# A change to a kernel

A Trainium2 kernel in raw Bass. Each change is traced through the code before it is run; then its result is given, and at the end why.

## The inputs

From the reference program:

~~~python
kernel_name = 'mk_adaln_attn_ffn_d1_seqx_r8_8ddb86'
~~~

The reference program's inputs, by name, type and shape:

~~~text
x: float32 [4, 256, 256]
fside_BxSxS_0: float32 [4, 256, 256]
cond_512: float32 [4, 64]
L0_cond_w: float32 [256]
L0_cond_u: float32 [256]
L0_attn_W_in: float32 [256, 256]
L0_attn_b_in: float32 [256]
L0_attn_W_gate: float32 [256, 256]
L0_attn_b_gate: float32 [256]
L0_attn_forget_lambda: float32 [256]
L0_cond2_w: float32 [256]
L0_cond2_u: float32 [256]
L0_ffn_w_router: float32 [8, 256]
L0_ffn_wg: float32 [8, 640, 256]
L0_ffn_wu: float32 [8, 640, 256]
L0_ffn_wd: float32 [8, 256, 640]
L0_ffn_sg: float32 [2, 640, 256]
L0_ffn_su: float32 [2, 640, 256]
L0_ffn_sd: float32 [2, 256, 640]
~~~

## The kernel

This version passes the check below. Parts that the changes do not touch are left out, as marked.

~~~python
from contextlib import ExitStack
import numpy as np
import concourse.bass as bass
from concourse import mybir
ALU = mybir.AluOpType
ACT = mybir.ActivationFunctionType
F32 = mybir.dt.float32
I32 = mybir.dt.int32
U32 = mybir.dt.uint32
AX_X = mybir.AxisListType.X
P = 128
B, T, C = 4, 256, 256
TD = 64
E, NSH, I = 8, 2, 640
CC = C // P
NTOK = B * T
TT = NTOK // P
TB = T // P
IC = I // P
GU = 2 * I
WCOLS = CC * GU + IC * C
DOWN = CC * GU
NTILES = 2 * TT + E - 1
NPAD = NTILES + 1
SEG = T + 1
W1 = CC * SEG + 1
BEFORE_PROJECT = 6
BEFORE_BETA = 8
NPAR = 7 * CC
RES = 4
ROW = C + 4
LIM = 30.0
EXP_LIM = float(np.exp(np.float32(LIM)))
def build(nc, ctx, xT, fT_d, cond, params, winT, wgateT, wrT, wall, slots, out):
    def sem(name):
        return ctx.enter_context(nc.semaphore(name))
    s_const_in = sem("const_in")
    s_f0_in = sem("f0_in")
    s_frest_in = sem("frest_in")
    s_x0_in = sem("x0_in")
    s_xrest_in = sem("xrest_in")
    s_attnw_in = sem("attnw_in")
    s_shared_in = sem("shared_in")
# ... lines 44 to 58 left out
    s_par3 = sem("par3")
    s_cond_s = sem("cond_s")
    s_cond_t = sem("cond_t")
    s_decay_f = sem("decay_f")
    s_sc_ok = sem("sc_ok")
    s_df = sem("df")
# ... lines 65 to 78 left out
    s_eu1 = sem("eu1")
    s_euv0 = sem("euv0")
    s_euv1 = sem("euv1")
    s_d0 = sem("d0")
    s_d1 = sem("d1")
    s_sc0 = sem("sc0")
    s_sc1 = sem("sc1")
    s_fb0 = sem("fb0")
    s_fb1 = sem("fb1")
    s_sum0 = sem("sum0")
    s_sum1 = sem("sum1")
    s_den0 = sem("den0")
    s_den1 = sem("den1")
    s_th0 = sem("th0")
    s_th1 = sem("th1")
    s_z0 = sem("z0")
    s_z1 = sem("z1")
    s_gate_r = sem("gate_r")
    s_gate_i = sem("gate_i")
    s_thr = sem("thr")
    s_thi = sem("thi")
    s_al = sem("al")
    s_sq = sem("sq")
    s_om = sem("om")
    s_beta = sem("beta")
    s_xb0 = sem("xb0")
    s_xb = sem("xb")
    s_h = sem("h")
    s_x1 = sem("x1")
    s_x2t = sem("x2t")
    s_lgt = sem("lgt")
# ... lines 110 to 159 left out
    def sb(name, shape, dt=F32):
        return ctx.enter_context(nc.sbuf_tensor("sb_" + name, shape, dt))
    WE = sb("weights", [P, E + NSH, WCOLS])
    Z1 = sb("z_first", [P, CC, T])
    X1T = sb("x1_t", [P, CC, T])
    X2T = sb("x2_t", [P, CC, T])
    XR = sb("x2_rows", [P, TT, ROW])
    IDENT2 = sb("ident_twice", [P, P])
    BASE = sb("base_rows", [P, TB, C])
    ACTS = sb("shared_act", [P, NSH, IC, T])
    TG = sb("tanh_gate", [P, 2, T])
    TGG = sb("gate_times_tanh", [P, 2, T])
    WIN = sb("w_in", [P, 2, CC, C])
    WR = sb("w_router", [P, CC, E])
    IDENT = sb("ident", [P, P])
    TRI = sb("tri", [P, P])
    ONES = sb("ones", [P, T])
    ZROW = sb("zero_row", [P, ROW])
    COND = sb("cond", [P, B, TD])
    PAR = sb("params", [P, 96])
    XS = sb("slot_rows", [P, 2, ROW])
    XST = sb("slot_x_t", [P, 2, CC, P])
    WT = sb("slot_weight", [P, NPAD])
    WM = sb("slot_weight_tmp", [P, NPAD])
    TK = sb("slot_token", [P, NPAD])
    TI = sb("slot_token_idx", [P, 2], U32)
    LG = sb("neg_logits", [P, TT, E])
    SC = sb("scores", [P, TT, E])
    MX = sb("top8", [P, TT, E])
    IX = sb("top8_idx", [P, TT, E], U32)
    IXF = sb("top2_idx", [P, 2, TT])
    OH = sb("onehot", [P, 2, TT, E])
    SEL = sb("chosen", [P, TT, E])
    TOT = sb("tile_totals", [P, E, TT])
    INC = sb("running_totals", [P, E, TT])
    POS = sb("positions", [P, E, TT])
    CMP = sb("compare", [P, NPAD, E])
    NT = sb("tiles_of_expert", [P, E])
    CT = sb("tiles_up_to", [P, E])
    ST = sb("first_slot", [P, E])
    SLF = sb("slot_f", [P, 2 * TT])
    SLI = sb("slot_idx", [P, 2 * TT], U32)
    EJF = sb("tile_expert", [P, NPAD])
    EJI = sb("tile_expert_i", [P, NPAD], I32)
    WS = sb("weight_sum", [P, TT])
    IOE = sb("iota_e", [P, TT, E])
    IO128 = sb("iota_128", [P, E, E])
    IOJ = sb("iota_tiles", [P, NPAD, E])
    MASK = sb("scan_mask", [P, E, TT])
    col = {}
    at = 0
    for name, n in (("w", 4), ("u", 4), ("bias", 4), ("lam", 2), ("hb", 4), ("ew", 4), ("dec0", 4),
                    ("sc", 2), ("lt", 2), ("ls", 2), ("ls2", 2), ("lp", 2), ("la", 2), ("lq", 2), ("lm", 2),
                    ("ct", 4), ("ctt", 4), ("df", 4), ("os", 4), ("op", 4), ("dec", 16), ("eps", 1), ("one", 1)):
        col[name] = (at, n)
        at += n
    assert at <= 96
    def par(name, i=0, n=None):
        a, k = col[name]
        return PAR[:, a + i:a + i + (k if n is None else n)]
    late = WE[:, RES:E, :].rearrange("p e n -> p (e n)")
    used = [0]
    def carve(region, at, n):
        a = at[0]
        at[0] += n
        return region[:, a:a + n]
    EK = carve(late, used, 2 * W1).rearrange("p (k w) -> p k w", k=2)
    EU = [carve(late, used, 2 * CC * T).rearrange("p (k n) -> p k n", k=2) for _ in range(2)]
    D = [carve(late, used, W1) for _ in range(2)]
    SF = carve(late, used, 2 * W1).rearrange("p (k w) -> p k w", k=2)
    SBK = carve(late, used, 2 * W1).rearrange("p (k w) -> p k w", k=2)
    TH = carve(late, used, CC * T)
    THR = carve(late, used, CC * T)
    THI = carve(late, used, CC * T)
    AL = carve(late, used, W1)
    XB = carve(late, used, W1)
    H = carve(late, used, W1)
    BT = THR
    assert used[0] <= (E - 1 - RES) * WCOLS
    XA = carve(late, used, CC * NTOK).rearrange("p (c n) -> p c n", c=CC)
    FA = carve(late, used, CC * NTOK).rearrange("p (c n) -> p c n", c=CC)
    assert used[0] <= (E - RES) * WCOLS
    used2 = [0]
    dead = WE[:, E, :]
    SG = carve(dead, used2, I)
    GA = carve(dead, used2, I)
    GAT = carve(dead, used2, I)
    YB = carve(dead, used2, 2 * C).rearrange("p (b n) -> p b n", b=2)
    def data(w1):
        return w1[:, 1:W1].rearrange("p (c t) -> p c t", c=CC)[:, :, 0:T]
    def two(a):
        return a.rearrange("p (c t) -> p c t", c=CC)
    PS = ctx.enter_context(nc.psum_tensor("ps", [P, 8, 512], F32))
    flat = PS[:, :, :].rearrange("p b n -> p (b n)")
# ... lines 254 to 257 left out
    LOGC = TB * E
    CUMC, TOTC = 64, 64 + TT * E
    block = ctx.enter_context(nc.Block())
    @block.sync
    def _(sp):
        rows = "(c p) n -> p c n"
        fv, xv = fT_d.rearrange(rows, p=P), xT.rearrange(rows, p=P)
        sp.dma_start(FA[:, :, 0:T], fv[:, :, 0:T]).then_inc(s_f0_in, 16)
        sp.dma_start(XA[:, :, 0:T], xv[:, :, 0:T]).then_inc(s_x0_in, 16)
        sp.dma_start(WIN[:, 0, :, :], winT.rearrange(rows, p=P)).then_inc(s_attnw_in, 16)
        sp.dma_start(WIN[:, 1, :, :], wgateT.rearrange(rows, p=P)).then_inc(s_attnw_in, 16)
        sp.dma_start(WR[:, :, :], wrT.rearrange(rows, p=P)).then_inc(s_attnw_in, 16)
        sp.dma_start(FA[:, :, T:], fv[:, :, T:]).then_inc(s_frest_in, 16)
        sp.dma_start(XA[:, :, T:], xv[:, :, T:]).then_inc(s_xrest_in, 16)
        for j in range(NSH):
            sp.dma_start(WE[:, E + j, :], wall[E + j]).then_inc(s_shared_in, 16)
        sp.wait_ge(s_zrow, 2)
        slot_v = slots.rearrange("(j p) c -> p j c", p=P)
        sp.dma_start(slot_v, ZROW[:, :].unsqueeze(1).to_broadcast([P, NPAD, ROW])).then_inc(s_slots_init, 16)
        sp.dma_start(out[NTOK:NTOK + P, :], ZROW[:, 0:C]).then_inc(s_out_stored, 16)
        for e in range(RES):
            sp.dma_start(WE[:, e, :], wall[e]).then_inc(s_early_in, 16)
        out_v = out[0:NTOK, :].rearrange("(b t p) c -> p b t c", b=B, p=P)
        with sp.Fori(1, B - 1) as n:
            sp.wait_ge(s_base, n)
            sp.dma_start(out_v[:, bass.ds(n - 1, 1), :, :], BASE[:, :, :].unsqueeze(1)).then_inc(s_out_stored, 16)
        sp.wait_ge(s_x1, B)
        sp.dma_start(WE[:, E - 1, :], wall[E - 1]).then_inc(s_late_in, 16)
        sp.wait_ge(s_z1, B)
        for e in range(RES, E - 1):
            sp.dma_start(WE[:, e, :], wall[e]).then_inc(s_late_in, 16)
        sp.wait_ge(s_base, B - 1)
        sp.dma_start(out_v[:, B - 2, :, :], BASE[:, :, :]).then_inc(s_out_stored, 16)
        sp.wait_ge(s_rows_done, 16 * 2 * TT)
        tiles = slots.rearrange("(j p) c -> p j c", p=P)
        xs = (s_xs_a, s_xs_b)
        for t in range(2):
            sp.dma_start(XS[:, t, :], tiles[:, t, :]).then_inc(xs[t], 16)
        sp.wait_ge(s_base, B)
        sp.dma_start(out_v[:, B - 1, :, :], BASE[:, :, :]).then_inc(s_out_stored, 16)
        with sp.Fori(1, NPAD // 2) as h:
            for p in range(2):
                t = sp.snap(2 * h + p)
                sp.wait_ge(s_xt_done, t - 1)
                sp.wait_ge(s_w_done, t - 1)
                sp.dma_start(XS[:, p:p + 1, :], tiles[:, bass.ds(t, 1), :]).then_inc(xs[p], 16)
    @block.gpsimd
    def _(pool):
# ... lines 306 to 309 left out
        g.memset(IDENT2[:, :], 0.0).then_inc(s_consts, 1)
        pool.wait_ge(s_consts, 4)
        g.affine_select(out=IDENT[:, :], in_=IDENT[:, :], compare_op=ALU.not_equal, fill=1.0, base=0,
                        pattern=[[-1, P]], channel_multiplier=1).then_inc(s_ident_ok, 1)
        g.affine_select(out=IDENT2[:, :], in_=IDENT2[:, :], compare_op=ALU.not_equal, fill=2.0, base=0,
                        pattern=[[-1, P]], channel_multiplier=1).then_inc(s_ident_ok, 1)
        g.affine_select(out=TRI[:, :], in_=TRI[:, :], compare_op=ALU.is_ge, fill=0.0, base=0,
                        pattern=[[1, P]], channel_multiplier=-1).then_inc(s_tri0, 1)
        exact = dict(allow_small_or_imprecise_dtypes=True)
        g.iota(ZROW[:, ROW - 1:ROW], [[0, 1]], base=NTOK, channel_multiplier=1, **exact).then_inc(s_zrow, 2)
        g.iota(XR[:, :, ROW - 1], [[P, TT]], base=0, channel_multiplier=1, **exact).then_inc(s_tokc, 1)
# ... lines 321 to 323 left out
        g.memset(MASK[:, :, :], 1.0).then_inc(s_seps, 1)
        pool.wait_ge(s_seps, 1)
        g.memset(MASK[:, :, 0:1], 0.0).then_inc(s_tri1, 1)
        pool.wait_ge(s_par3, 2)
        g.tensor_tensor(par("ls"), par("ls"), par("lt"), ALU.mult).then_inc(s_par3, 1)
        pool.wait_ge(s_par3, 3)
        g.tensor_tensor(par("ls2"), par("ls"), par("ls"), ALU.mult).then_inc(s_par3, 1)
        pool.wait_ge(s_par3, 4)
        g.tensor_scalar(par("lp"), par("ls2"), 1.0 / 17, 1.0 / 15, ALU.mult, ALU.add).then_inc(s_par3, 1)
        step = 5
        for k in (13, 11, 9, 7, 5, 3, 1):
            pool.wait_ge(s_par3, step)
            g.tensor_tensor(par("lp"), par("lp"), par("ls2"), ALU.mult).then_inc(s_par3, 1)
            pool.wait_ge(s_par3, step + 1)
            g.tensor_scalar(par("lp"), par("lp"), 1.0 / k, None, ALU.add).then_inc(s_par3, 1)
            step += 2
        pool.wait_ge(s_par3, step)
        g.tensor_tensor(par("lp"), par("lp"), par("ls"), ALU.mult).then_inc(s_par3, 1)
        pool.wait_ge(s_par3, step + 1)
        g.tensor_scalar(par("lp"), par("lp"), -8.0, None, ALU.mult).then_inc(s_par3, 1)
        g.tensor_scalar(par("lm"), par("lam"), 0.0, -4.0, ALU.max, ALU.mult).then_inc(s_par3, 1)
        pool.wait_ge(s_par3, step + 3)
        g.tensor_tensor(par("sc"), par("lp"), par("lm"), ALU.add).then_inc(s_sc_ok, 1)
        pool.wait_ge(s_sl_done, 1)
        pool.wait_ge(s_xrc, 1)
        pool.wait_ge(s_xr, B)
        pool.wait_ge(s_slots_init, 16)
        for k in range(2):
            for tt in range(TT):
                j = k * TT + tt
                g.indirect_dma_start(slots, bass.IndirectOffsetOnAxis(SLI[:, j:j + 1], axis=0),
                                     XR[:, tt, :], None).then_inc(s_rows_done, 16)
        def accumulate(t, p, first=False):
            pool.wait_ge(s_y_done, t + 1)
            if not first:
                pool.wait_ge(s_acc, 16 * t)
            pool.sem_inc(s_turn, 1)
            pool.wait_ge(s_out_stored, 16 * (B + 1))
            g.indirect_dma_start(out, bass.IndirectOffsetOnAxis(TI[:, p:p + 1], axis=0), YB[:, p, :],
                                 None, compute_op=ALU.add).then_inc(s_acc, 16)
        accumulate(0, 0, first=True)
        with pool.Fori(0, NTILES // 2) as h:
            for k in range(2):
                accumulate(2 * h + (1 + k), (1 + k) % 2)
        pool.wait_ge(s_acc, 16 * NTILES)
    def tokens(tile, n):
        return tile[:, :, n * T:(n + 1) * T] if isinstance(n, int) else tile[:, :, bass.ds(n * T, T)]
    def first(n):
        return isinstance(n, int) and n == 0
    def column(name, n, i=0):
        a, _ = col[name]
        return PAR[:, a + i + n:a + i + n + 1] if isinstance(n, int) else PAR[:, bass.ds(n + (a + i), 1)]
    @block.scalar
    def _(act):
        a = nc.scalar
        act.dma_start(PAR[:, 0:NPAR], params).then_inc(s_const_in, 16)
        act.dma_start(COND[:, :, :], cond.partition_broadcast(P)).then_inc(s_const_in, 16)
        def keys(n, n1):
            act.wait_ge(s_kmin, n1)
            a.activation(data(EK[:, 0, :]), data(EK[:, 1, :]), ACT.Exp).then_inc(s_ek, 1)
        def decays(n, n1, L):
            for cc in range(CC):
                last = a.activation(D[L][:, 1 + cc * SEG:1 + cc * SEG + T], ONES[:, :], ACT.Copy,
                                    scale=column("dec", n, (L * CC + cc) * B))
            last.then_inc((s_d0, s_d1)[L], 1)
        def exp_uk(n, n1, L):
            for cc in range(CC):
                last = a.activation(EU[L][:, 0, cc * T:(cc + 1) * T], tokens(FA, n)[:, cc, :], ACT.Exp,
                                    bias=par("u", L * CC + cc, 1))
            last.then_inc((s_eu0, s_eu1)[L], 1)
        def next_keys(n, n1):
            n2 = n + 2 if isinstance(n, int) else act.snap(n + 2)
            keys(n1, n2)
            decays(n1, n2, 0)
            exp_uk(n1, n2, 0)
        def tanh_x(n, n1):
            if first(n):
                act.wait_ge(s_x0_in, 16)
            else:
                act.wait_ge(s_xrest_in, 16)
            a.activation(two(TH), tokens(XA, n), ACT.Tanh, scale=0.5).then_inc(s_th0, 1)
        def invert(n, n1, L):
            act.wait_ge((s_den0, s_den1)[L], n1)
            if L == 1:
                act.wait_ge(s_xb0, n1)
            a.activation(Z1[:, :, :], two(EU[L][:, 0, :]), ACT.Ln).then_inc((s_ln0, s_ln1)[L], 1)
            act.wait_ge((s_ln0, s_ln1)[L], n)
            a.activation(Z1[:, :, :], Z1[:, :, :], ACT.Exp, scale=-1.0).then_inc((s_rc0, s_rc1)[L], 1)
        def gates(n, n1):
            act.wait_ge(s_gate_r, n1)
# ... lines 414 to 423 left out
            for cc in range(CC):
                last = a.activation(THI[:, cc * T:(cc + 1) * T], psI[:, cc * T:(cc + 1) * T], ACT.Tanh,
                                    scale=0.5, bias=par("hb", cc, 1))
            last.then_inc(s_thi, 1)
            act.wait_ge(s_al, n1)
            a.activation(two(BT), data(AL), ACT.Square).then_inc(s_sq, 1)
            act.wait_ge(s_sq, n1)
            a.activation(BT, BT, ACT.Identity, scale=-1.0, bias=par("one")).then_inc(s_om, 1)
        def beta(n, n1):
            act.wait_ge(s_om, n1)
            a.activation(BT, BT, ACT.Sqrt, bias=par("eps")).then_inc(s_beta, 1)
        def tanh_x1(n, n1):
            act.wait_ge(s_x1, n1)
            a.activation(two(TH), X1T[:, :, :], ACT.Tanh, scale=0.5).then_inc(s_th1, 1)
        def rows(n, n1):
            act.wait_ge(s_x2t, n1)
            dst = XR[:, 2 * n:2 * n + 2, 0:C] if isinstance(n, int) else XR[:, bass.ds(2 * n, 2), 0:C]
            a.copy(dst, psR.rearrange("p (t c) -> p t c", t=TB)).then_inc(s_xr, 1)
        def base_rows(m, m1):
            act.wait_ge(s_down_done, m1)
            act.wait_ge(s_out_stored, 16 * m1)
            a.activation(BASE[:, :, :].rearrange("p t c -> p (t c)"), psB, ACT.Copy,
                         scale=0.5).then_inc(s_base, 1)
        def tanh_gate(m, c):
            act.wait_ge(s_gu_done, m * (NSH * IC) + (c + 1))
            if c >= 2:
                act.wait_ge(s_act_done, m * (NSH * IC) + (c - 1))
            a.activation(TG[:, c % 2, :], PS[:, c % 4, 0:T], ACT.Tanh, scale=0.5).then_inc(s_tg_done, 1)
        act.wait_ge(s_const_in, 32)
        a.activation(par("ew"), par("w"), ACT.Exp).then_inc(s_par0, 1)
        act.wait_ge(s_par0, 1)
        a.activation(par("dec0"), par("ew"), ACT.Exp, scale=-1.0).then_inc(s_par1, 1)
        keys(0, 1)
        act.wait_ge(s_cond_s, 1)
        a.activation(par("ctt"), par("ct"), ACT.Tanh, scale=0.5).then_inc(s_cond_t, 1)
        act.wait_ge(s_thr_lam, 1)
        a.activation(par("lt"), par("la"), ACT.Exp, scale=-1.0).then_inc(s_par2, 1)
        act.wait_ge(s_decay_f, 1)
        act.wait_ge(s_ones_ok, 1)
        decays(0, 1, 0)
        exp_uk(0, 1, 0)
        decays(0, 1, 1)
        exp_uk(0, 1, 1)
        tanh_x(0, 1)
        act.wait_ge(s_sc_ok, 1)
        gates(0, 1)
        beta(0, 1)
        tanh_x1(0, 1)
        next_keys(0, 1)
        def batch(n, n1, m, last):
            rows(m, n)
# ... lines 475 to 489 left out
            if last:
                act.wait_ge(s_lg, B)
                a.activation(SC[:, :, :], LG[:, :, :], ACT.Exp).then_inc(s_r_e, 1)
            else:
                next_keys(n, n1)
            base_rows(m, n)
        with act.Fori(1, B - 1) as n:
            n1 = act.snap(n + 1)
            batch(n, n1, act.snap(n - 1), False)
        batch(B - 1, B, B - 2, True)
        rows(B - 1, B)
        for c in range(NSH * IC):
            tanh_gate(B - 1, c)
        def slot_x(t, p):
            act.wait_ge(s_xt_done, t + 1)
            act.wait_ge(s_at_done, t - 1)
            act.wait_ge(s_up_done, t - 1)
            a.copy(XST[:, p, :, :].rearrange("p c n -> p (c n)"), psX).then_inc(s_xst_done, 1)
        def silu(t, p, first):
            act.wait_ge(s_gate_done, t + 1)
            if not first:
                act.wait_ge(s_ga_done, t)
            a.activation(SG, psGU[p][:, 0:I], ACT.Silu).then_inc(s_sg_done, 1)
        def act_t(t):
            act.wait_ge(s_at_done, t + 1)
            a.copy(GAT, psA).then_inc(s_att_done, 1)
# ... lines 516 to 518 left out
        base_rows(B - 1, B)
        silu(0, 0, True)
        with act.Fori(0, NTILES // 2) as h:
            for k in range(2):
# ... lines 523 to 525 left out
                slot_x(t + 1, 1 - p)
                silu(t, p, False)
        act_t(NTILES - 1)
    @block.vector
    def _(dve):
        v = nc.vector
        for row in (EK[:, 0, :], EK[:, 1, :], D[0], D[1], AL, XB):
            v.memset(row[:, 0:W1:SEG], 0.0)
        v.memset(par("eps"), 1e-6)
        v.memset(par("one"), 1.0)
        v.memset(ONES[:, :], 1.0).then_inc(s_ones_ok, 1)
        def key_min(n, n1):
            dve.wait_ge(s_f0_in if first(n) else s_frest_in, 16)
            v.tensor_scalar(data(EK[:, 1, :]), tokens(FA, n), LIM, None, ALU.min).then_inc(s_kmin, 1)
        key_min(0, 1)
        dve.wait_ge(s_const_in, 32)
        v.scalar_tensor_tensor(par("la"), par("lam"), -1.0, par("lam"), ALU.mult, ALU.max).then_inc(s_thr_lam, 1)
        v.tensor_reduce(par("ct"), COND[:, :, :], AX_X, ALU.add).then_inc(s_cond_s, 1)
        v.tensor_scalar(par("hb"), par("bias"), 0.5, None, ALU.mult)
        dve.wait_ge(s_cond_t, 1)
        v.tensor_scalar(par("df"), par("ctt"), 0.25, 0.75, ALU.mult, ALU.add).then_inc(s_df, 1)
        v.tensor_scalar(par("os"), par("ctt"), -0.05, -0.45, ALU.mult, ALU.add)
        v.tensor_scalar(par("op"), par("ctt"), 0.05, 0.45, ALU.mult, ALU.add)
        dve.wait_ge(s_df, 1)
        dve.wait_ge(s_par1, 1)
        for lc in range(2 * CC):
            last = v.tensor_scalar(par("dec", lc * B, B), par("df"), par("dec0", lc, 1), None, ALU.mult)
        last.then_inc(s_decay_f, 1)
        dve.wait_ge(s_par2, 1)
        v.tensor_scalar(par("lq"), par("lt"), 2.0, None, ALU.add).then_inc(s_par3, 1)
        dve.wait_ge(s_par3, 1)
        v.reciprocal(par("ls"), par("lq")).then_inc(s_par3, 1)
        def keys(n, n1):
            dve.wait_ge(s_ek, n1)
            v.tensor_tensor(data(EK[:, 1, :]), data(EK[:, 0, :]), tokens(FA, n), ALU.mult).then_inc(s_ekv, 1)
        def euk_v(n, n1, L):
            dve.wait_ge((s_eu0, s_eu1)[L], n1)
            v.scalar_tensor_tensor(two(EU[L][:, 1, :]), two(EU[L][:, 0, :]), EXP_LIM, tokens(FA, n), ALU.min,
                                   ALU.mult).then_inc((s_euv0, s_euv1)[L], 1)
        def scans(n, n1, L, back):
            if not back:
                dve.wait_ge((s_d0, s_d1)[L], n1)
                dve.wait_ge(s_ekv, n1)
            for k in range(2):
                if back:
                    last = v.tensor_tensor_scan(SBK[:, k, ::-1], D[L][:, ::-1], EK[:, k, ::-1], 0.0,
                                                ALU.mult, ALU.add)
                else:
                    last = v.tensor_tensor_scan(SF[:, k, :], D[L], EK[:, k, :], 0.0, ALU.mult, ALU.add)
            if back:
                last.then_inc((s_sc0, s_sc1)[L], 1)
        def sums(n, n1, L):
            dve.wait_ge((s_sc0, s_sc1)[L], n1)
            for cc in range(CC):
                a0 = 1 + cc * SEG
                last = v.scalar_tensor_tensor(SF[:, :, a0:a0 + T], SBK[:, :, a0 + 1:a0 + 1 + T], D[L][:, a0:a0 + 1],
                                              SF[:, :, a0:a0 + T], ALU.mult, ALU.add)
            last.then_inc((s_fb0, s_fb1)[L], 1)
            dve.wait_ge((s_fb0, s_fb1)[L], n1)
            dve.wait_ge((s_euv0, s_euv1)[L], n1)
            v.scalar_tensor_tensor(two(EU[L][:, 0, :]), two(EU[L][:, 0, :]), EXP_LIM, data(SF[:, 0, :]), ALU.min,
                                   ALU.add).then_inc((s_sum0, s_sum1)[L], 1)
            v.tensor_tensor(two(EU[L][:, 1, :]), data(SF[:, 1, :]), two(EU[L][:, 1, :]),
                            ALU.add).then_inc((s_sum0, s_sum1)[L], 1)
            dve.wait_ge((s_sum0, s_sum1)[L], 2 * n + 1)
            v.tensor_scalar(EU[L][:, 0, :], EU[L][:, 0, :], 1e-8, None, ALU.max).then_inc((s_den0, s_den1)[L], 1)
        def gated(n, n1, L, dst, between=()):
            dve.wait_ge((s_rc0, s_rc1)[L], n1)
            dve.wait_ge((s_den0, s_den1)[L], n1)
            v.tensor_tensor(two(EU[L][:, 0, :]), two(EU[L][:, 0, :]), Z1[:, :, :],
                            ALU.mult).then_inc((s_t0, s_t1)[L], 1)
            dve.wait_ge((s_sum0, s_sum1)[L], 2 * n1)
            v.scalar_tensor_tensor(two(EU[L][:, 1, :]), two(EU[L][:, 1, :]), column("os", n), Z1[:, :, :],
                                   ALU.mult, ALU.mult).then_inc((s_nr0, s_nr1)[L], 1)
            for step in between[0:1]:
                step()
            dve.wait_ge((s_t0, s_t1)[L], n)
            dve.wait_ge((s_nr0, s_nr1)[L], n1)
            v.scalar_tensor_tensor(EU[L][:, 1, :], EU[L][:, 0, :], -2.0, EU[L][:, 1, :], ALU.add,
                                   ALU.mult).then_inc((s_zp0, s_zp1)[L], 1)
            for step in between[1:2]:
                step()
            for step in between[2:3]:
                step()
            dve.wait_ge((s_th0, s_th1)[L], n1)
            dve.wait_ge((s_zp0, s_zp1)[L], n)
            if L == 1:
                dve.wait_ge(s_gu_done, n * (NSH * IC))
            v.scalar_tensor_tensor(dst[:, :, :], two(TH), 1.0, two(EU[L][:, 1, :]), ALU.add,
                                   ALU.mult).then_inc((s_z0, s_z1)[L], 1)
        def attention(n, n1):
            dve.wait_ge(s_thi, n1)
            v.scalar_tensor_tensor(data(XB), two(THI), 1.0, Z1[:, :, :], ALU.add, ALU.mult).then_inc(s_xb0, 1)
            dve.wait_ge(s_xb0, n1)
            dve.wait_ge(s_beta, n1)
            v.scalar_tensor_tensor(data(XB), data(XB), 0.5, two(BT), ALU.mult, ALU.mult).then_inc(s_xb, 1)
            dve.wait_ge(s_xb, n1)
            v.tensor_tensor_scan(H, AL, XB, 0.0, ALU.mult, ALU.add).then_inc(s_h, 1)
            dve.wait_ge(s_h, n1)
            dve.wait_ge(s_x0_in if first(n) else s_xrest_in, 16)
            v.tensor_tensor(X1T[:, :, :], tokens(XA, n), data(H), ALU.add).then_inc(s_x1, 1)
        def neg_logits(n, n1):
            dve.wait_ge(s_lgt, n1)
            dst = LG[:, 2 * n:2 * n + 2, :] if isinstance(n, int) else LG[:, bass.ds(2 * n, 2), :]
            v.tensor_scalar(dst, psL[:, 0:LOGC].rearrange("p (t e) -> p t e", t=TB), -1.0, 88.0, ALU.mult,
                            ALU.min).then_inc(s_lg, 1)
        def shared_mul(m, c):
            dve.wait_ge(s_tg_done, m * (NSH * IC) + (c + 1))
            v.scalar_tensor_tensor(TGG[:, c % 2, :], TG[:, c % 2, :], 1.0, PS[:, c % 4, 0:T], ALU.add,
                                   ALU.mult).then_inc(s_tgg_done, 1)
        def shared_out(m, c):
            j, ic = divmod(c, IC)
            dve.wait_ge(s_tgg_done, m * (NSH * IC) + (c + 1))
            v.tensor_tensor(ACTS[:, j, ic, :], TGG[:, c % 2, :], PS[:, c % 4, T:2 * T],
                            ALU.mult).then_inc(s_act_done, 1)
        def shared_act(m, c):
            shared_mul(m, c)
            shared_out(m, c)
        def divided(L, dst):
            dve.wait_ge((s_den0, s_den1)[L], 1)
            v.reciprocal(dst[:, :, :], two(EU[L][:, 0, :])).then_inc((s_rc0, s_rc1)[L], 1)
            dve.wait_ge((s_rc0, s_rc1)[L], 1)
            dve.wait_ge((s_sum0, s_sum1)[L], 2)
            v.scalar_tensor_tensor(two(EU[L][:, 1, :]), two(EU[L][:, 1, :]), column("op", 0), dst[:, :, :],
                                   ALU.mult, ALU.mult).then_inc((s_nr0, s_nr1)[L], 1)
        def sigmoid_times(L, dst):
            dve.wait_ge((s_th0, s_th1)[L], 1)
            dve.wait_ge((s_nr0, s_nr1)[L], 1)
            v.scalar_tensor_tensor(dst[:, :, :], two(TH), 1.0, two(EU[L][:, 1, :]), ALU.add,
                                   ALU.mult).then_inc((s_z0, s_z1)[L], 1)
        def first_front():
            keys(0, 1)
            scans(0, 1, 0, False)
            scans(0, 1, 0, True)
            euk_v(0, 1, 0)
            sums(0, 1, 0)
            divided(0, Z1)
            sigmoid_times(0, Z1)
            scans(0, 1, 1, False)
            scans(0, 1, 1, True)
            euk_v(0, 1, 1)
            sums(0, 1, 1)
            divided(1, X2T)
            attention(0, 1)
            sigmoid_times(1, X2T)
        def front(n, n1, m):
            keys(n, n1)
            scans(n, n1, 0, False)
            scans(n, n1, 0, True)
            neg_logits(m, n)
            euk_v(n, n1, 0)
            sums(n, n1, 0)
            shared_act(m, 0)
            euk_v(n, n1, 1)
            gated(n, n1, 0, Z1, (lambda: shared_mul(m, 1), lambda: shared_out(m, 1)))
            scans(n, n1, 1, False)
            shared_act(m, 2)
            shared_act(m, 3)
            scans(n, n1, 1, True)
            shared_act(m, 4)
            shared_act(m, 5)
            sums(n, n1, 1)
            shared_act(m, 6)
            attention(n, n1)
            shared_act(m, 7)
            gated(n, n1, 1, X2T, (lambda: shared_mul(m, 8), lambda: shared_out(m, 8),
                                  lambda: shared_mul(m, 9)))
            shared_out(m, 9)
# ... lines 694 to 701 left out
        M = B - 1
        fl = "p t e -> p (t e)"
        dve.wait_ge(s_r_e, 1)
        v.tensor_scalar(SC[:, :, :], SC[:, :, :], 1.0, None, ALU.add).then_inc(s_r_e1, 1)
        dve.wait_ge(s_r_e1, 1)
        v.reciprocal(SC[:, :, :].rearrange(fl), SC[:, :, :].rearrange(fl)).then_inc(s_r_s, 1)
# ... lines 708 to 747 left out
        dve.wait_ge(s_r_cmp, 1)
        v.tensor_reduce(NT[:, :], CMP[:, 0:E, :], AX_X, ALU.add).then_inc(s_r_red, 1)
        dve.wait_ge(s_r_red, 1)
        v.tensor_tensor_scan(CT[:, :], ONES[:, 0:E], NT[:, :], 0.0, ALU.mult, ALU.add).then_inc(s_r_ct, 1)
# ... lines 752 to 763 left out
        dve.wait_ge(s_r_oh, 2)
        v.tensor_reduce(SLF[:, :], OH[:, :, :, :].rearrange("p k t e -> p (k t) e"), AX_X, ALU.add).then_inc(s_r_slot, 1)
        dve.wait_ge(s_r_slot, 2)
        v.tensor_copy(SLI[:, :], SLF[:, :]).then_inc(s_sl_done, 1)
        v.tensor_tensor(CMP[:, :, :], IOJ[:, :, :], CT[:, :].unsqueeze(1).to_broadcast([P, NPAD, E]),
                        ALU.is_ge).then_inc(s_r_ej, 1)
        dve.wait_ge(s_r_ej, 1)
        v.tensor_reduce(EJF[:, :], CMP[:, :, :], AX_X, ALU.add).then_inc(s_r_ejr, 1)
        dve.wait_ge(s_r_ejr, 1)
        v.tensor_scalar(EJF[:, :], EJF[:, :], float(E - 1), None, ALU.min).then_inc(s_r_ejm, 1)
        dve.wait_ge(s_r_ejm, 1)
        v.tensor_copy(EJI[:, :], EJF[:, :]).then_inc(s_ej_done, 1)
# ... lines 776 to 778 left out
        def weights(t, p, loads):
            dve.wait_ge(xs[p], loads)
            c1 = (slice(t, t + 1) if isinstance(t, int) else bass.ds(t, 1))
            v.tensor_scalar(WM[:, c1], XS[:, p, C:C + 1], EJF[:, c1], XS[:, p, C + 2:C + 3], ALU.is_equal,
                            ALU.mult).then_inc(s_w0_done, 1)
            v.tensor_copy(TK[:, c1], XS[:, p, C + 3:C + 4])
            dve.wait_ge(s_w0_done, t + 1)
            v.tensor_tensor(WT[:, c1], WM[:, c1], XS[:, p, C + 1:C + 2], ALU.add).then_inc(s_w_done, 1)
        def gate_up(t, p, first):
            dve.wait_ge(s_sg_done, t + 1)
            dve.wait_ge(s_up_done, t + 1)
            if not first:
                dve.wait_ge(s_at_done, t)
            v.tensor_tensor(GA, SG, psGU[p][:, I:2 * I], ALU.mult).then_inc(s_ga_done, 1)
        def weighted(t, p, wait_acc):
            dve.wait_ge(s_dn_done, t + 1)
            if wait_acc:
                dve.wait_ge(s_acc, 16 * (t - 1))
            c1 = (slice(t, t + 1) if isinstance(t, int) else bass.ds(t, 1))
            v.tensor_scalar(YB[:, p, :], psGU[p][:, GU:GU + C], WT[:, c1], None, ALU.mult)
            v.tensor_copy(TI[:, p:p + 1], TK[:, c1]).then_inc(s_y_done, 1)
        weights(0, 0, 16)
        gate_up(0, 0, True)
        for t in (1, 2):
            weights(t, t % 2, 16 * (t // 2 + 1))
# ... lines 804 to 814 left out
    def _(pe):
        mm = nc.tensor.matmul
        def project(n, n1):
            pe.wait_ge(s_z0, n1)
            if first(n):
                pe.wait_ge(s_attnw_in, 48)
            else:
                pe.wait_ge(s_xr, n)
            for g, ps, done in ((1, psR, s_gate_r), (0, psI, s_gate_i)):
                for ec in range(CC):
                    for dc in range(CC):
                        last = mm(ps[:, ec * T:(ec + 1) * T], WIN[:, g, dc, ec * P:(ec + 1) * P], Z1[:, dc, :],
                                  start=(dc == 0), stop=(dc == CC - 1))
                last.then_inc(done, 1)
        def to_rows(n, n1):
            pe.wait_ge(s_z1, n1)
            pe.wait_ge(s_thi, n1)
            for tt in range(TB):
                for cc in range(CC):
# ... lines 834 to 843 left out
        def x1_rows(n):
            if not first(n):
                pe.wait_ge(s_base, n)
            for tt in range(TB):
                for cc in range(CC):
                    mm(psB[:, tt * C + cc * P:tt * C + (cc + 1) * P], X1T[:, cc, tt * P:(tt + 1) * P],
                       IDENT2[:, :], start=(tt + cc == 0), stop=False)
        def shared_gate_up(m, chunks):
            for c in chunks:
                j, ic = divmod(c, IC)
                if c >= 4:
                    pe.wait_ge(s_act_done, m * (NSH * IC) + (c - 3))
                for g in range(2):
                    for hc in range(CC):
                        a0 = hc * GU + g * I + ic * P
                        last = mm(PS[:, c % 4, g * T:(g + 1) * T], WE[:, E + j, a0:a0 + P], X2T[:, hc, :],
                                  start=(hc == 0), stop=(hc == CC - 1))
                last.then_inc(s_gu_done, 1)
        def shared_down(m, experts, tiles=range(TB)):
            for j in experts:
                for tt in tiles:
                    for ic in range(IC):
                        if tt == 0:
                            pe.wait_ge(s_act_done, m * (NSH * IC) + (j * IC + ic + 1))
                        a0 = DOWN + ic * C
                        last = mm(psB[:, tt * C:(tt + 1) * C], ACTS[:, j, ic, tt * P:(tt + 1) * P],
                                  WE[:, E + j, a0:a0 + C], start=False,
                                  stop=(j + tt + ic == NSH + TB + IC - 3))
            if j + tt == NSH + TB - 2:
                last.then_inc(s_down_done, 1)
# ... lines 874 to 878 left out
        def batch(n, n1, m):
            shared_gate_up(m, range(BEFORE_PROJECT))
            project(n, n1)
            shared_gate_up(m, range(BEFORE_PROJECT, NSH * IC))
# ... lines 883 to 898 left out
        sel = SEL[:, :, :].rearrange("p t e -> p e t")
        mm(psL[:, CUMC:CUMC + TT * E], TRI[:, :], sel, start=True, stop=True)
        mm(psL[:, TOTC:TOTC + TT * E], ONES[:, 0:P], sel, start=True, stop=True).then_inc(s_r_cnt, 1)
        x1_rows(B - 1)
        shared_gate_up(B - 1, range(1, NSH * IC))
# ... lines 904 to 914 left out
        def expert(t):
            c1 = (slice(t, t + 1) if isinstance(t, int) else bass.ds(t, 1))
            return pe.value_load(EJI[0:1, c1], min_val=0, max_val=E - 1)
        def slot_x(t, p, loads):
            pe.wait_ge(xs[p], loads)
            pe.wait_ge(s_xst_done, t)
            for cc in range(CC):
                last = nc.tensor.transpose(psX[:, cc * P:(cc + 1) * P], XS[:, p, cc * P:(cc + 1) * P], IDENT[:, :])
            last.then_inc(s_xt_done, 1)
# ... lines 924 to 936 left out
        def act_t(t):
            pe.wait_ge(s_ga_done, t + 1)
            for ic in range(IC):
                last = nc.tensor.transpose(psA[:, ic * P:(ic + 1) * P], GA[:, ic * P:(ic + 1) * P], IDENT[:, :])
            last.then_inc(s_at_done, 1)
        def down(t, p):
            e = expert(t)
            pe.wait_ge(s_att_done, t + 1)
            for ic in range(IC):
                last = mm(psGU[p][:, GU:GU + C], GAT[:, ic * P:(ic + 1) * P],
                          wflat[:, bass.ds(e * WCOLS + (DOWN + ic * C), C)], start=(ic == 0), stop=(ic == IC - 1))
            last.then_inc(s_dn_done, 1)
        pe.wait_ge(s_act_done, B * NSH * IC)
        gate_up(0, 0, False)
        pe.wait_ge(s_base, B)
        pe.wait_ge(s_xst_done, 2)
# ... lines 953 to 957 left out
        with pe.Fori(1, NTILES // 2) as h:
            for k in range(2):
# ... lines 960 to 962 left out
                act_t(t - 1)
                gate_up(t, p, True)
                down(t - 1, 1 - p)
        act_t(NTILES - 1)
        down(NTILES - 1, (NTILES - 1) % 2)
def kernel(x, fside_BxSxS_0, cond_512, L0_cond_w, L0_cond_u, L0_attn_W_in, L0_attn_b_in, L0_attn_W_gate,
           L0_attn_b_gate, L0_attn_forget_lambda, L0_cond2_w, L0_cond2_u, L0_ffn_w_router, L0_ffn_wg,
           L0_ffn_wu, L0_ffn_wd, L0_ffn_sg, L0_ffn_su, L0_ffn_sd):
    import concourse.bacc as bacc
    from concourse.bass_utils import run_bass_kernel_spmd
    def arr(a):
        return np.ascontiguousarray(np.asarray(a))
    def columns(*vectors):
        return arr(np.concatenate([arr(v).reshape(CC, P).T for v in vectors], axis=1))
    def weights(g, u, d):
        g, u, d = arr(g), arr(u), arr(d)
        n = g.shape[0]
        gu = np.concatenate([g.transpose(0, 2, 1), u.transpose(0, 2, 1)], axis=2)
        gu = gu.reshape(n, CC, P, GU).transpose(0, 2, 1, 3).reshape(n, P, CC * GU)
        dn = d.transpose(0, 2, 1).reshape(n, IC, P, C).transpose(0, 2, 1, 3).reshape(n, P, IC * C)
        return np.concatenate([gu, dn], axis=2)
    arrays = {
        "xT": arr(arr(x).reshape(NTOK, C).T),
        "fT": arr(arr(fside_BxSxS_0).reshape(NTOK, C).T),
        "cond": arr(cond_512),
        "params": columns(L0_cond_w, L0_cond2_w, L0_cond_u, L0_cond2_u, L0_attn_b_in, L0_attn_b_gate,
                          L0_attn_forget_lambda),
        "winT": arr(arr(L0_attn_W_in).T),
        "wgateT": arr(arr(L0_attn_W_gate).T),
        "wrT": arr(arr(L0_ffn_w_router).T),
        "wall": arr(np.concatenate([weights(L0_ffn_wg, L0_ffn_wu, L0_ffn_wd),
                                    weights(L0_ffn_sg, L0_ffn_su, L0_ffn_sd)], axis=0)),
    }
    nc = bacc.Bacc("TRN2", target_bir_lowering=False, num_devices=1)
    args = {k: nc.dram_tensor(k, a.shape, mybir.dt.from_np(a.dtype), kind="ExternalInput").ap()
            for k, a in arrays.items()}
    slots = nc.dram_tensor("slots", [NPAD * P, ROW], F32, kind="Internal").ap()
    out = nc.dram_tensor("out", [NTOK + P, C], F32, kind="ExternalOutput").ap()
    with ExitStack() as ctx:
        build(nc, ctx, args["xT"], args["fT"], args["cond"], args["params"], args["winT"], args["wgateT"],
              args["wrT"], args["wall"], slots, out)
    r = run_bass_kernel_spmd(nc, [arrays], core_ids=[0])
    return r.results[0]["out"][0:NTOK].reshape(B, T, C)
~~~

## The check

Each version is built for the chip and then run in the instruction-level simulator with its race detector on. The run must end, and the outputs must be finite and agree with the reference within bounds. A version can fail by a data race, a semaphore race, a deadlock, NaN or inf, wrong values, a read of memory that it has not written, or a refusal by the build. The simulator fills memory that was never written with NaN and refuses most reads of bytes that still belong to an earlier tile.

## Change 1, to the kernel above

~~~diff
--- before.py
+++ after.py
@@ -31,7 +31,7 @@
 ROW = C + 4
 LIM = 30.0
 EXP_LIM = float(np.exp(np.float32(LIM)))
-def build(nc, ctx, xT, fT_d, cond, params, winT, wgateT, wrT, wall, slots, out):
+def build(nc, ctx, xT, fT_d, params, winT, wgateT, wrT, wall, slots, out):
     def sem(name):
         return ctx.enter_context(nc.semaphore(name))
     s_const_in = sem("const_in")
@@ -87,6 +87,8 @@
     s_fb1 = sem("fb1")
     s_sum0 = sem("sum0")
     s_sum1 = sem("sum1")
+    s_ns0 = sem("numerator_sum0")
+    s_ns1 = sem("numerator_sum1")
     s_den0 = sem("den0")
     s_den1 = sem("den1")
     s_th0 = sem("th0")
@@ -97,6 +99,7 @@
     s_gate_i = sem("gate_i")
     s_thr = sem("thr")
     s_thi = sem("thi")
+    s_thi1 = sem("thi1")
     s_al = sem("al")
     s_sq = sem("sq")
     s_om = sem("om")
@@ -175,8 +178,8 @@
     TRI = sb("tri", [P, P])
     ONES = sb("ones", [P, T])
     ZROW = sb("zero_row", [P, ROW])
-    COND = sb("cond", [P, B, TD])
-    PAR = sb("params", [P, 96])
+    PARIN = sb("params_in", [P, NPAR + B * TD])
+    PAR = sb("params", [P, 84])
     XS = sb("slot_rows", [P, 2, ROW])
     XST = sb("slot_x_t", [P, 2, CC, P])
     WT = sb("slot_weight", [P, NPAD])
@@ -213,10 +216,15 @@
                     ("ct", 4), ("ctt", 4), ("df", 4), ("os", 4), ("op", 4), ("dec", 16), ("eps", 1), ("one", 1)):
         col[name] = (at, n)
         at += n
-    assert at <= 96
+        if name == "lam":
+            assert at == NPAR
+            at = 0
+            COL_IN = dict(col)
+    assert at <= 84
+    COND = PARIN[:, NPAR:].rearrange("p (b t) -> p b t", b=B)
     def par(name, i=0, n=None):
         a, k = col[name]
-        return PAR[:, a + i:a + i + (k if n is None else n)]
+        return (PARIN if name in COL_IN else PAR)[:, a + i:a + i + (k if n is None else n)]
     late = WE[:, RES:E, :].rearrange("p e n -> p (e n)")
     used = [0]
     def carve(region, at, n):
@@ -344,6 +352,16 @@
         g.tensor_scalar(par("lm"), par("lam"), 0.0, -4.0, ALU.max, ALU.mult).then_inc(s_par3, 1)
         pool.wait_ge(s_par3, step + 3)
         g.tensor_tensor(par("sc"), par("lp"), par("lm"), ALU.add).then_inc(s_sc_ok, 1)
+        for L in range(2):
+            pool.wait_ge((s_fb0, s_fb1)[L], 1)
+            pool.wait_ge((s_euv0, s_euv1)[L], 1)
+            g.tensor_tensor(two(EU[L][:, 1, :]), data(SF[:, 1, :]), two(EU[L][:, 1, :]),
+                            ALU.add).then_inc((s_ns0, s_ns1)[L], 1)
+        pool.wait_ge(s_thi, 1)
+        pool.wait_ge(s_z0, 1)
+        g.tensor_scalar(THI, THI, 1.0, None, ALU.add).then_inc(s_thi1, 1)
+        pool.wait_ge(s_thi1, 1)
+        g.tensor_tensor(data(XB), two(THI), Z1[:, :, :], ALU.mult).then_inc(s_xb0, 1)
         pool.wait_ge(s_sl_done, 1)
         pool.wait_ge(s_xrc, 1)
         pool.wait_ge(s_xr, B)
@@ -376,8 +394,7 @@
     @block.scalar
     def _(act):
         a = nc.scalar
-        act.dma_start(PAR[:, 0:NPAR], params).then_inc(s_const_in, 16)
-        act.dma_start(COND[:, :, :], cond.partition_broadcast(P)).then_inc(s_const_in, 16)
+        act.dma_start(PARIN[:, :], params).then_inc(s_const_in, 16)
         def keys(n, n1):
             act.wait_ge(s_kmin, n1)
             a.activation(data(EK[:, 0, :]), data(EK[:, 1, :]), ACT.Exp).then_inc(s_ek, 1)
@@ -449,19 +466,20 @@
             if c >= 2:
                 act.wait_ge(s_act_done, m * (NSH * IC) + (c - 1))
             a.activation(TG[:, c % 2, :], PS[:, c % 4, 0:T], ACT.Tanh, scale=0.5).then_inc(s_tg_done, 1)
-        act.wait_ge(s_const_in, 32)
+        act.wait_ge(s_const_in, 16)
         a.activation(par("ew"), par("w"), ACT.Exp).then_inc(s_par0, 1)
         act.wait_ge(s_par0, 1)
         a.activation(par("dec0"), par("ew"), ACT.Exp, scale=-1.0).then_inc(s_par1, 1)
-        keys(0, 1)
         act.wait_ge(s_cond_s, 1)
         a.activation(par("ctt"), par("ct"), ACT.Tanh, scale=0.5).then_inc(s_cond_t, 1)
+        keys(0, 1)
         act.wait_ge(s_thr_lam, 1)
         a.activation(par("lt"), par("la"), ACT.Exp, scale=-1.0).then_inc(s_par2, 1)
         act.wait_ge(s_decay_f, 1)
         act.wait_ge(s_ones_ok, 1)
         decays(0, 1, 0)
         exp_uk(0, 1, 0)
+        act.wait_ge(s_decay_f, 2)
         decays(0, 1, 1)
         exp_uk(0, 1, 1)
         tanh_x(0, 1)
@@ -538,19 +556,20 @@
             dve.wait_ge(s_f0_in if first(n) else s_frest_in, 16)
             v.tensor_scalar(data(EK[:, 1, :]), tokens(FA, n), LIM, None, ALU.min).then_inc(s_kmin, 1)
         key_min(0, 1)
-        dve.wait_ge(s_const_in, 32)
+        dve.wait_ge(s_const_in, 16)
+        v.tensor_reduce(par("ct"), COND[:, :, :], AX_X, ALU.add).then_inc(s_cond_s, 1)
         v.scalar_tensor_tensor(par("la"), par("lam"), -1.0, par("lam"), ALU.mult, ALU.max).then_inc(s_thr_lam, 1)
-        v.tensor_reduce(par("ct"), COND[:, :, :], AX_X, ALU.add).then_inc(s_cond_s, 1)
         v.tensor_scalar(par("hb"), par("bias"), 0.5, None, ALU.mult)
         dve.wait_ge(s_cond_t, 1)
         v.tensor_scalar(par("df"), par("ctt"), 0.25, 0.75, ALU.mult, ALU.add).then_inc(s_df, 1)
-        v.tensor_scalar(par("os"), par("ctt"), -0.05, -0.45, ALU.mult, ALU.add)
-        v.tensor_scalar(par("op"), par("ctt"), 0.05, 0.45, ALU.mult, ALU.add)
         dve.wait_ge(s_df, 1)
         dve.wait_ge(s_par1, 1)
         for lc in range(2 * CC):
             last = v.tensor_scalar(par("dec", lc * B, B), par("df"), par("dec0", lc, 1), None, ALU.mult)
-        last.then_inc(s_decay_f, 1)
+            if lc % CC == CC - 1:
+                last.then_inc(s_decay_f, 1)
+        v.tensor_scalar(par("os"), par("ctt"), -0.05, -0.45, ALU.mult, ALU.add)
+        v.tensor_scalar(par("op"), par("ctt"), 0.05, 0.45, ALU.mult, ALU.add)
         dve.wait_ge(s_par2, 1)
         v.tensor_scalar(par("lq"), par("lt"), 2.0, None, ALU.add).then_inc(s_par3, 1)
         dve.wait_ge(s_par3, 1)
@@ -574,7 +593,7 @@
                     last = v.tensor_tensor_scan(SF[:, k, :], D[L], EK[:, k, :], 0.0, ALU.mult, ALU.add)
             if back:
                 last.then_inc((s_sc0, s_sc1)[L], 1)
-        def sums(n, n1, L):
+        def sums(n, n1, L, both=True):
             dve.wait_ge((s_sc0, s_sc1)[L], n1)
             for cc in range(CC):
                 a0 = 1 + cc * SEG
@@ -585,16 +604,17 @@
             dve.wait_ge((s_euv0, s_euv1)[L], n1)
             v.scalar_tensor_tensor(two(EU[L][:, 0, :]), two(EU[L][:, 0, :]), EXP_LIM, data(SF[:, 0, :]), ALU.min,
                                    ALU.add).then_inc((s_sum0, s_sum1)[L], 1)
-            v.tensor_tensor(two(EU[L][:, 1, :]), data(SF[:, 1, :]), two(EU[L][:, 1, :]),
-                            ALU.add).then_inc((s_sum0, s_sum1)[L], 1)
-            dve.wait_ge((s_sum0, s_sum1)[L], 2 * n + 1)
+            if both:
+                v.tensor_tensor(two(EU[L][:, 1, :]), data(SF[:, 1, :]), two(EU[L][:, 1, :]),
+                                ALU.add).then_inc((s_ns0, s_ns1)[L], 1)
+            dve.wait_ge((s_sum0, s_sum1)[L], n1)
             v.tensor_scalar(EU[L][:, 0, :], EU[L][:, 0, :], 1e-8, None, ALU.max).then_inc((s_den0, s_den1)[L], 1)
         def gated(n, n1, L, dst, between=()):
             dve.wait_ge((s_rc0, s_rc1)[L], n1)
             dve.wait_ge((s_den0, s_den1)[L], n1)
             v.tensor_tensor(two(EU[L][:, 0, :]), two(EU[L][:, 0, :]), Z1[:, :, :],
                             ALU.mult).then_inc((s_t0, s_t1)[L], 1)
-            dve.wait_ge((s_sum0, s_sum1)[L], 2 * n1)
+            dve.wait_ge((s_ns0, s_ns1)[L], n1)
             v.scalar_tensor_tensor(two(EU[L][:, 1, :]), two(EU[L][:, 1, :]), column("os", n), Z1[:, :, :],
                                    ALU.mult, ALU.mult).then_inc((s_nr0, s_nr1)[L], 1)
             for step in between[0:1]:
@@ -616,6 +636,8 @@
         def attention(n, n1):
             dve.wait_ge(s_thi, n1)
             v.scalar_tensor_tensor(data(XB), two(THI), 1.0, Z1[:, :, :], ALU.add, ALU.mult).then_inc(s_xb0, 1)
+            recurrence(n, n1)
+        def recurrence(n, n1):
             dve.wait_ge(s_xb0, n1)
             dve.wait_ge(s_beta, n1)
             v.scalar_tensor_tensor(data(XB), data(XB), 0.5, two(BT), ALU.mult, ALU.mult).then_inc(s_xb, 1)
@@ -645,7 +667,7 @@
             dve.wait_ge((s_den0, s_den1)[L], 1)
             v.reciprocal(dst[:, :, :], two(EU[L][:, 0, :])).then_inc((s_rc0, s_rc1)[L], 1)
             dve.wait_ge((s_rc0, s_rc1)[L], 1)
-            dve.wait_ge((s_sum0, s_sum1)[L], 2)
+            dve.wait_ge((s_ns0, s_ns1)[L], 1)
             v.scalar_tensor_tensor(two(EU[L][:, 1, :]), two(EU[L][:, 1, :]), column("op", 0), dst[:, :, :],
                                    ALU.mult, ALU.mult).then_inc((s_nr0, s_nr1)[L], 1)
         def sigmoid_times(L, dst):
@@ -658,15 +680,16 @@
             scans(0, 1, 0, False)
             scans(0, 1, 0, True)
             euk_v(0, 1, 0)
-            sums(0, 1, 0)
+            sums(0, 1, 0, both=False)
             divided(0, Z1)
             sigmoid_times(0, Z1)
+            dve.wait_ge(s_ns0, 1)
             scans(0, 1, 1, False)
             scans(0, 1, 1, True)
             euk_v(0, 1, 1)
-            sums(0, 1, 1)
+            sums(0, 1, 1, both=False)
             divided(1, X2T)
-            attention(0, 1)
+            recurrence(0, 1)
             sigmoid_times(1, X2T)
         def front(n, n1, m):
             keys(n, n1)
@@ -984,9 +1007,10 @@
     arrays = {
         "xT": arr(arr(x).reshape(NTOK, C).T),
         "fT": arr(arr(fside_BxSxS_0).reshape(NTOK, C).T),
-        "cond": arr(cond_512),
-        "params": columns(L0_cond_w, L0_cond2_w, L0_cond_u, L0_cond2_u, L0_attn_b_in, L0_attn_b_gate,
-                          L0_attn_forget_lambda),
+        "params": arr(np.concatenate([
+            columns(L0_cond_w, L0_cond2_w, L0_cond_u, L0_cond2_u, L0_attn_b_in, L0_attn_b_gate,
+                    L0_attn_forget_lambda),
+            np.broadcast_to(arr(cond_512).reshape(1, B * TD), (P, B * TD))], axis=1)),
         "winT": arr(arr(L0_attn_W_in).T),
         "wgateT": arr(arr(L0_attn_W_gate).T),
         "wrT": arr(arr(L0_ffn_w_router).T),
@@ -999,7 +1023,7 @@
     slots = nc.dram_tensor("slots", [NPAD * P, ROW], F32, kind="Internal").ap()
     out = nc.dram_tensor("out", [NTOK + P, C], F32, kind="ExternalOutput").ap()
     with ExitStack() as ctx:
-        build(nc, ctx, args["xT"], args["fT"], args["cond"], args["params"], args["winT"], args["wgateT"],
+        build(nc, ctx, args["xT"], args["fT"], args["params"], args["winT"], args["wgateT"],
               args["wrT"], args["wall"], slots, out)
     r = run_bass_kernel_spmd(nc, [arrays], core_ids=[0])
     return r.results[0]["out"][0:NTOK].reshape(B, T, C)
~~~

### Trace

1. The hunks, in order.
 - `build` loses `cond`.
 - New semaphores `s_ns0`, `s_ns1`, `s_thi1`.
 - `COND [P,4,64]` and `PAR [P,96]` become `PARIN [P,270]` and `PAR [P,84]`. `COND` becomes a view of `PARIN`, and `par` picks one of the two tensors.
 - Pool gains two numerator adds (`EU`, `SF`), an in-place `THI + 1` and the product into `XB`.
 - Scalar: one constant DMA with waits of 16, `keys(0, 1)` after `ctt`, and a new wait `s_decay_f >= 2`.
 - Vector prologue: `ct` before `la`, `s_decay_f` incremented twice, `os`/`op` moved behind `dec`.
 - `sums` gets `both`, and `s_sum*` now rises once per call. `gated` and `divided` wait on `s_ns*`. `attention` is split, and `first_front` uses `recurrence` plus a new wait.
 - Host: `params` carries cond broadcast to 128 rows.

2. Columns. Inputs: w 4 + u 4 + bias 4 + lam 2 = 14 = `NPAR` (7·2), so the assert holds. `at` restarts at 0: hb, ew, dec0 = 12; eight pairs from sc to lm = 16, giving 28; ct, ctt, df, os, op = 20, giving 48; dec 16 gives 64; eps and one give 66, at most 84. `COL_IN = dict(col)` is taken when only the four input names exist. `column` always uses `PAR`, and its printed callers pass "dec", "os", "op", all in `PAR`. No name is read from the wrong tensor.

3. Host side. `columns` gives (128, 14), the broadcast gives (128, 256), so axis 1 gives (128, 270), the shape of `PARIN[:, :]`. `PARIN[:, 14:]` viewed as b=4, t=64 has the row-major order of cond reshaped to 256. The reduction over t gives 4 values for `ct`. Space grows by 354 − 352 = 2 floats, 8 bytes per partition, which is small.

4. `s_const_in`. One DMA adds 16, and both printed waits ask for 16. The Trainium skill's DMA page says the full 16 means all data has landed. Is a 32 left anywhere? Not in the printed lines.

5. Prologue cycle? Vector: `key_min` needs only the f0 DMA and increments `s_kmin`; then const, `ct` (`s_cond_s`), `la`, `hb`, wait `s_cond_t`. Scalar: `ew`, `dec0`, wait `s_cond_s`, `ctt`, then `keys` waits `s_kmin`, already issued by Vector before `ct`. Scalar next waits `s_thr_lam`, which Vector increments before its wait on `s_cond_t`. Nothing points backwards.

6. `dec`. lc 0..3 writes columns lc·4. The increment comes at lc = 1 and lc = 3. `decays(0,1,0)` reads offsets (0+cc)·4, that is lc 0 and 1, after `s_decay_f >= 1`. `decays(0,1,1)` reads lc 2 and 3 after `act.wait_ge(s_decay_f, 2)`. Both increments come from one in-order engine. Later `decays` calls on Scalar follow the wait for 2.

7. `os`/`op` carry no increment. Does `divided` see `op` complete? `lq` follows them on Vector with `then_inc(s_par3, 1)`, then `dve.wait_ge(s_par3, 1)`. The Vector queue is strict FIFO, so this later instruction's completion covers them, long before `column("op", 0)`. `ctt` was awaited earlier. The reorder closes.

8. `s_sum*`. Trip 0: `sums` adds 1, and the wait is `n1` = 1. Trip 1: total 2, wait 2. Trip 3: total 4, wait 4. The clamp on `EU[L][:, 0, :]` therefore always follows its sum. The old thresholds 2n+1, 2 and 2·n1 are all replaced in the printed lines.

9. Pool numerator, L=0. It reads `SF[:, 1, :]`, written by `sums`, whose last write of `SF` increments `s_fb0`, and `EU[0][:, 1, :]`, written by `euk_v` with `s_euv0`. Pool waits for both at 1. Vector meanwhile works on `EU[0][:, 0, :]` and reads `SF[:, 0, :]`, which do not overlap Pool's write. `divided` waits `s_ns0 >= 1` before touching `EU[0][:, 1, :]`. Could `scans(0,1,1,False)` overwrite `SF` during Pool's read? `divided(0)` already waited, and `dve.wait_ge(s_ns0, 1)` stands before the scan.

10. L=1. Pool waits `s_fb1`, `s_euv1` at 1. `divided(1, X2T)` waits `s_ns1 >= 1`, so the next `SF` writer, `front(1)`, comes afterwards. Scalar's `exp_uk` writes only half 0 of `EU`.

11. Do two engines incrementing `s_ns*` confuse a wait? Pool makes the first increment. Vector's first comes in `front(1)` after its own wait for 1; then `gated` waits `n1` = 2, up to 4 at n = 3. Likewise `s_fb*` and `s_euv*` reach 2 only after Vector has passed `s_ns* >= 1`, which follows Pool's waits. No early satisfaction is possible.

12. Pool and `THI`. Scalar's last half increments `s_thi`. Pool waits 1, adds 1.0 in place, increments `s_thi1`, and waits for it before the product. That wait meets the skill's GPSIMD warning that consecutive Pool instructions are no barrier. `Z1` is written by `sigmoid_times(0, Z1)`, incrementing `s_z0`, also awaited. All operands are fp32 SBUF, legal for Pool, and the `tensor_scalar` form matches one already used there.

13. Who rewrites `THI` next? `gates(1)` needs `project(1)`, which waits `s_z0 >= 2`. Vector gives that in `gated(1)`, after `recurrence(0,1)` waited `s_xb0 >= 1`. Pool increments `s_xb0` after both of its `THI` instructions. That same chain keeps the second increments of `s_thi` and `s_z0` behind Pool's waits.

14. Who rewrites `Z1` next? `invert(1,2,0)` has no `s_xb0` wait, a possible race with Pool's read. It waits `s_den0 >= 2`, which Vector issues in `front(1)` after `recurrence(0,1)`. It closes there. `project(0)`'s read of `Z1` is covered too: Pool's `s_thi` comes after `s_gate_i` through Scalar.

15. `XB`. Pool writes columns 1..256 and 258..513; Vector's early memset wrote 0, 257, 514, so they are disjoint. `recurrence` waits `s_xb0 >= 1` before reading and scaling. For n = 1 Vector itself makes increment 2, and Scalar's `invert` with L = 1 waits for 2. The direct Vector wait on `s_thi` lost at n = 0 is replaced through `s_xb0`. The value (tanh+1)·Z1 is unchanged.

16. Pool's place in the order. The block sits after `s_sc_ok`, so Scalar's wait for `s_sc_ok` before `gates(0)` does not depend on it. It waits for first-batch events and precedes only routing stores that need `s_sl_done`. `WE` slots 4 to 7 are overwritten only after `s_x1 >= B` or `s_z1 >= B`, later than Pool's work. No cycle appears.

17. `batch`, `gates`, `to_rows` and `gate_up` are partly left out, and nothing is assumed of them. The riskiest new access is Pool's read of `Z1` and `THI` beside Scalar's next writes; `dve.wait_ge(s_xb0, n1)` in `recurrence` closes it. No fault is found; the forecast is a pass.

Verdict before the run: it passes the check (chance of passing: 90 in 100).

### Result

The version passed the check.

## Why change 1 passed

A near version failed with a semaphore race:

~~~text
SemaphoreRace: DVE (I-704) waits for semaphore $151 sum0 >= 1, which can be met by Pool (I-188) (incremented it to 1) and also by DVE (I-702) (incremented it to 2): on hardware the wait may pass after either.
~~~

From that version to this one:

~~~diff
--- before.py
+++ after.py
@@ -88,4 +88,6 @@
     s_sum0 = sem("sum0")
     s_sum1 = sem("sum1")
+    s_ns0 = sem("numerator_sum0")
+    s_ns1 = sem("numerator_sum1")
     s_den0 = sem("den0")
     s_den1 = sem("den1")
@@ -355,5 +357,5 @@
             pool.wait_ge((s_euv0, s_euv1)[L], 1)
             g.tensor_tensor(two(EU[L][:, 1, :]), data(SF[:, 1, :]), two(EU[L][:, 1, :]),
-                            ALU.add).then_inc((s_sum0, s_sum1)[L], 1)
+                            ALU.add).then_inc((s_ns0, s_ns1)[L], 1)
         pool.wait_ge(s_thi, 1)
         pool.wait_ge(s_z0, 1)
@@ -605,6 +607,6 @@
             if both:
                 v.tensor_tensor(two(EU[L][:, 1, :]), data(SF[:, 1, :]), two(EU[L][:, 1, :]),
-                                ALU.add).then_inc((s_sum0, s_sum1)[L], 1)
-            dve.wait_ge((s_sum0, s_sum1)[L], 2 * n + 1)
+                                ALU.add).then_inc((s_ns0, s_ns1)[L], 1)
+            dve.wait_ge((s_sum0, s_sum1)[L], n1)
             v.tensor_scalar(EU[L][:, 0, :], EU[L][:, 0, :], 1e-8, None, ALU.max).then_inc((s_den0, s_den1)[L], 1)
         def gated(n, n1, L, dst, between=()):
@@ -613,5 +615,5 @@
             v.tensor_tensor(two(EU[L][:, 0, :]), two(EU[L][:, 0, :]), Z1[:, :, :],
                             ALU.mult).then_inc((s_t0, s_t1)[L], 1)
-            dve.wait_ge((s_sum0, s_sum1)[L], 2 * n1)
+            dve.wait_ge((s_ns0, s_ns1)[L], n1)
             v.scalar_tensor_tensor(two(EU[L][:, 1, :]), two(EU[L][:, 1, :]), column("os", n), Z1[:, :, :],
                                    ALU.mult, ALU.mult).then_inc((s_nr0, s_nr1)[L], 1)
@@ -666,5 +668,5 @@
             v.reciprocal(dst[:, :, :], two(EU[L][:, 0, :])).then_inc((s_rc0, s_rc1)[L], 1)
             dve.wait_ge((s_rc0, s_rc1)[L], 1)
-            dve.wait_ge((s_sum0, s_sum1)[L], 2)
+            dve.wait_ge((s_ns0, s_ns1)[L], 1)
             v.scalar_tensor_tensor(two(EU[L][:, 1, :]), two(EU[L][:, 1, :]), column("op", 0), dst[:, :, :],
                                    ALU.mult, ALU.mult).then_inc((s_nr0, s_nr1)[L], 1)
@@ -682,5 +684,5 @@
             divided(0, Z1)
             sigmoid_times(0, Z1)
-            dve.wait_ge(s_sum0, 2)
+            dve.wait_ge(s_ns0, 1)
             scans(0, 1, 1, False)
             scans(0, 1, 1, True)
~~~

The easiest place to break was the clamp in `sums`. In the first batch, Pool's numerator add and Vector's denominator sum become ready from the same events, `s_fb0` and `s_euv0`, and nothing orders their completions.

In the near version both incremented `s_sum0`, and Vector's clamp waited `dve.wait_ge((s_sum0, s_sum1)[L], 2 * n + 1)`, which is 1 at n = 0. The message names this: the DVE wait `sum0 >= 1` can be met by Pool (I-188) or by DVE (I-702). If Pool finished first, the wait would say nothing about the denominator sum in `EU[0][:, 0, :]`, which the clamp reads.

In this version Pool's add increments `s_ns0` or `s_ns1`. Only Vector's denominator sum increments `s_sum0` or `s_sum1`, once per call, and the clamp waits for `n1`: 1, 2, 3, 4 over the four batches.

The deciding rule is stated in the message: a wait that either of two unordered increments can meet may pass after either. The Vector page adds why this matters on a chip: without a wait, a same-engine read after write can be stale. A chip run of the near version was not run.

The trace in hindsight. The forecast was right. Steps 8 and 11 decided it: one `s_sum*` increment per call, and Pool's first `s_ns*` increment ordered before Vector's.

Step 16 is false in "precedes only routing stores that need `s_sl_done`": Pool's program also goes on to the output accumulations, from `accumulate(0, 0, first=True)`. The absence of a cycle is unaffected.

Step 14's "Pool's `s_thi` comes after `s_gate_i` through Scalar" rests on left-out lines of `gates`; the wait on `s_gate_i` is not printed. So step 17's "nothing is assumed of them" is not true of `gates`.

The pass settles, for the simulator, the doubts about Pool's reads of `SF`, `THI` and `Z1` and about the prologue order.

To carry over. When part of a vector sequence moves to another engine, check each semaphore it increments: if the remaining engine also increments it with no order between the two, a threshold that either increment can meet no longer identifies which result is ready.
